# A change to a kernel

A Trainium2 kernel in raw Bass. Each change is traced through the code before it is run; then its result is given, and at the end why.

## The inputs

The reference program's inputs, by name, type and shape:

~~~text
x: float32 [1, 256, 512]
ctx_2048: float32 [1, 4096, 512]
L0_xattn_wq: float32 [512, 512]
L0_xattn_bq: float32 [512]
L0_xattn_wkv: float32 [1024, 512]
L0_xattn_bkv: float32 [1024]
L0_xattn_wp: float32 [512, 512]
L0_xattn_bp: float32 [512]
L0_attn_weight_qkv: float32 [3072, 512]
L0_attn_weight_proj: float32 [512, 2048]
L0_ffn_w_gate_up: float32 [4096, 512]
L0_ffn_w_down: float32 [512, 2048]
~~~

## The kernel

This version passes the check below. Parts that the changes do not touch are left out, as marked.

~~~python
from contextlib import ExitStack
import numpy as np
import concourse.bass as bass
from concourse import mybir
F32 = mybir.dt.float32
F32R = mybir.dt.float32r
BF16 = mybir.dt.bfloat16
ALU = mybir.AluOpType
ACT = mybir.ActivationFunctionType
AX = mybir.AxisListType
P = 128
N = 256
NT = N // P
D = 512
KT = D // P
M = 4096
H = 16
# ... lines 18 to 26 stand in the diff
CW = 4 * N
XSCALE = float(DH) ** -0.5
NKV = 4
QPG = 4
HD = 128
SSCALE = float(HD) ** -0.5
MASKED = -3.0e38
BLOCKS = NT * (NT + 1) // 2
MAGIC = 12582912.0
QMAX = 127.0
QMIN_SCALE = 1e-8
EPS = 1e-5
CTX0 = 2
NCTX = M // D
SK = CTX0 + NCTX
SV = SK + 1
SQ0 = SK + 2
FF0 = SQ0 + 2 * NKV
FF_UNITS = 4
NSTREAM = FF0 + 3 * FF_UNITS
class Order:
    def __init__(self, eng, sem):
        self.eng, self.sem, self.base, self.n, self.start = eng, sem, 0, 0, 0
# ... lines 50 to 58 left out
def positive(value):
    return not isinstance(value, int) or value > 0
def wait(eng, sem, value):
    if positive(value):
        eng.wait_ge(sem, value)
def perceiver(nc, x_in, stream, wq_in, wp_in, bias_cols, bias_rows, out):
    with ExitStack() as ctx:
        def sem(name):
            return ctx.enter_context(nc.semaphore(name))
        def sb(name, shape, dt, scope=None):
            return (scope or ctx).enter_context(nc.sbuf_tensor(name, shape, dt))
# ... lines 70 to 103 left out
        with ExitStack() as ab:
            v_all = sb("v_all", [P, H, MT, DH], F32, ab)
# ... lines 106 to 111 left out
                sx_row = sb("sx_row", [P, N], F32, prep)
                in_q = sb("in_q", [P, NT, D], BF16, prep)
                in_t = sb("in_t", [P, KT, N], BF16, prep)
                w_amax = sb("w_amax", [P, KT], F32, prep)
                w_inv = sb("w_inv", [P, KT], F32, prep)
                wq_s = sb("wq_s", [P, KT], F32, prep)
                wp_s = sb("wp_s", [P, KT], F32, prep)
            k_stack = [sb("k_stack0", [P, M], F32R, ab)]
            q_max = [sb("q_max0", [P, N], F32R, ab)]
            q_stack = [sb("q_stack0", [P, N], F32R, ab)]
            q_max.append(sb("q_max1", [P, N], F32R, ab))
            q_stack.append(sb("q_stack1", [P, N], F32R, ab))
            v_head = [sb("v_head0", [P, MT, DH], F32, ab)]
            with ExitStack() as a:
                wkv_h, wkv_l = [], []
                for i in range(2):
                    wkv_h.append(sb(f"wkv_h{i}", [P, KT, D], F32R, a))
                    wkv_l.append(sb(f"wkv_l{i}", [P, KT, D], F32R, a))
                kh_buf = sb("kh_buf", [P, KT, D], F32R, a)
                kl_buf = sb("kl_buf", [P, KT, D], F32R, a)
            with ExitStack() as b:
                k_stack.append(sb("k_stack1", [P, M], F32R, b))
# ... lines 134 to 139 stand in the diff
            h_ring.append(sb("h_ring2", [P, KT, D], F32R, cd))
            l_ring.append(sb("l_ring2", [P, KT, D], F32R, cd))
            xt_h = sb("xt_h", [P, KT, N], F32R, cd)
            xt_l = sb("xt_l", [P, KT, N], F32R, cd)
            out_q = sb("out_q", [P, NT, D], BF16, cd)
            out_t = sb("out_t", [P, KT, N], BF16, cd)
            with ExitStack() as c:
                mask = sb("mask", [P, P], F32, c)
                mask_r = sb("mask_r", [P, P], F32R, c)
                ident_r = sb("ident_r", [P, P], F32R, c)
                kt_h = sb("kt_h", [P, NKV, N], F32R, c)
                kt_l = sb("kt_l", [P, NKV, N], F32R, c)
                vs_h = sb("vs_h", [P, NT, NKV * HD], F32R, c)
                vs_l = sb("vs_l", [P, NT, NKV * HD], F32R, c)
                vg_h = sb("vg_h", [P, NT, HD], F32R, c)
                vg_l = sb("vg_l", [P, NT, HD], F32R, c)
                qt_h = sb("qt_h", [P, QPG, N], F32R, c)
                qt_l = sb("qt_l", [P, QPG, N], F32R, c)
                probs = sb("probs", [P, 2, BLOCKS * P], F32, c)
                pt_h = sb("pt_h", [P, 2, BLOCKS * P], F32R, c)
                pt_l = sb("pt_l", [P, 2, BLOCKS * P], F32R, c)
                ot_h = sb("ot_h", [P, QPG, N], F32R, c)
# ... lines 162 to 167 left out
        ps = ctx.enter_context(nc.psum_tensor("ps", [P, 8, 512], F32))
        def bank(i):
            return ps[:, i, :]
# ... lines 171 to 176 left out
        f_loaded = [sem(f"f_loaded{i}") for i in range(3)]
        h_ready, l_ready = sem("h_ready"), sem("l_ready")
        piece_loaded = [sem(f"piece_loaded{kt}") for kt in range(KT)]
        piece_h, piece_l, wv_loaded = sem("piece_h"), sem("piece_l"), sem("wv_loaded")
        x_loaded, rows_loaded, w_loaded = sem("x_loaded"), sem("rows_loaded"), [sem("w_loaded0"), sem("w_loaded1")]
        biases_loaded = sem("biases_loaded")
        w_used = sem("w_used")
        consts_ready = sem("consts_ready")
        pool_order, dve_order = sem("pool_order"), sem("dve_order")
        dve_order_b, dve_order_c = sem("dve_order_b"), sem("dve_order_c")
        var_ready, rstd_ready = sem("var_ready"), sem("rstd_ready")
        quant_ready, tr_done, tr_evac = sem("quant_ready"), sem("tr_done"), sem("tr_evac")
        diag_ready, row_done, row_evac = sem("diag_ready"), sem("row_done"), sem("row_evac")
        q_done, qh_ready, ql_ready = sem("q_done"), sem("qh_ready"), sem("ql_ready")
        q_stored = sem("q_stored")
        v_done, v_evac = sem("v_done"), sem("v_evac")
        k_done, kh_evac, kl_evac = sem("k_done"), sem("kh_evac"), sem("kl_evac")
        k_stored = [sem(f"k_stored{g}") for g in range(KT)]
        ks_loaded = [[sem(f"ks_loaded{i}_{half}") for half in range(2)] for i in range(2)]
        qm_loaded = [sem(f"qm_loaded{i}") for i in range(2)]
        qs_loaded = [sem(f"qs_loaded{i}") for i in range(2)]
        k0_loaded = sem("k0_loaded")
# ... lines 199 to 204 stand in the diff
        ot_evac, merge_done, o_done = sem("ot_evac"), sem("merge_done"), sem("o_done")
        proj_done = sem("proj_done")
        xhat_ready, xt_done, xth_ready, xtl_ready = sem("xhat_ready"), sem("xt_done"), sem("xth_ready"), sem("xtl_ready")
        mask_ready = sem("mask_ready")
        lin_done, linh_ready, linl_ready = sem("lin_done"), sem("linh_ready"), sem("linl_ready")
        sc_done, bias_ready, inv_ready = sem("sc_done"), sem("bias_ready"), sem("inv_ready")
        mask_rounded = sem("mask_rounded")
        pe_ready, pn_ready = sem("pe_ready"), sem("pn_ready")
        pt_done, pth_ready, ptl_ready = sem("pt_done"), sem("pth_ready"), sem("ptl_ready")
        vg_ready, av_done, oth_ready, otl_ready = sem("vg_ready"), sem("av_done"), sem("oth_ready"), sem("otl_ready")
        pp_done = sem("pp_done")
        gu_done, gate_ready, hid_ready = sem("gu_done"), sem("gate_ready"), sem("hid_ready")
        hth_ready, htl_ready = sem("hth_ready"), sem("htl_ready")
        down_done, down_added, out_stored = sem("down_done"), sem("down_added"), sem("out_stored")
        block = ctx.enter_context(nc.Block())
        def slot(s):
            return s % 2 if s < FF0 else (s - FF0 + 2) % 3
        def uses(s):
            return sum(slot(r) == slot(s) for r in range(CTX0 + 1, s + 1))
        def load(sp, s, which):
            sp.dma_start(f_ring[which][:], stream[s]).then_inc(f_loaded[which], 16)
        def high(act, s, which, loads):
# ... lines 227 to 234 left out
        def key_bank(c, g):
            return bank(g if isinstance(c, int) and c == 0 else g % 2)
        def value_bank(c, mt):
            return bank((4 if isinstance(c, int) and c == 0 else 2) + mt % 2)
# ... lines 239 to 259 left out
        def quantize(order, values, biggest, scale, inverse, tiles):
# ... lines 261 to 263 left out
            for t in range(tiles):
                order.step(nc.vector.tensor_scalar(values[:, t, :], values[:, t, :], inverse[:, t:t + 1],
                                                   MAGIC, ALU.mult, ALU.add))
            order.step(nc.vector.tensor_scalar(values, values, MAGIC, QMAX, ALU.subtract, ALU.min))
        def scales(order, biggest, scale, inverse):
            order.step(nc.vector.tensor_scalar(scale, biggest, 1.0 / QMAX, QMIN_SCALE, ALU.mult, ALU.max))
            order.step(nc.vector.reciprocal(inverse, scale))
        def quantize_tokens(order, values, tok_q, heads_maxima=None):
            order.step(nc.vector.tensor_reduce(amax[:], values[:] if heads_maxima is None else heads_maxima[:],
                                               axis=AX.X, op=ALU.max, apply_absolute_value=True))
            scales(order, amax[:], tok_s[:], tok_inv[:])
            for t in range(NT):
                order.step(nc.vector.tensor_scalar(values[:, t, :], values[:, t, :], tok_inv[:, t:t + 1],
                                                   MAGIC, ALU.mult, ALU.add))
                order.step(nc.vector.tensor_scalar(values[:, t, :], values[:, t, :], MAGIC, QMAX,
                                                   ALU.subtract, ALU.min))
                nc.vector.tensor_scalar_max(tok_q[:, t, :], values[:, t, :], -QMAX).then_inc(quant_ready, 1)
        def transpose_tokens(t, tok_q):
            to = bank(4 + t).bitcast(BF16).rearrange("p (k n) -> p k n", n=P)
            for kt in range(KT):
                last = nc.tensor.transpose(to[:, kt, :], tok_q[:, t, kt * P:(kt + 1) * P], ident_b[:])
            return last
# ... lines 286 to 294 stand in the diff
            return isinstance(u, int) and u == FF_UNITS - 1
        def needs_third(u):
            return not isinstance(u, int) or u + 2 < FF_UNITS
        @block.sync
        def _(sp):
            for kt in range(KT):
                sp.dma_start(wkv_raw[:, 0, kt, :], stream[0][:, kt, :]).then_inc(piece_loaded[kt], 16)
                sp.dma_start(f_ring[0][:, kt, :], stream[CTX0][:, kt, :]).then_inc(piece_loaded[kt], 16)
            sp.dma_start(wkv_raw[:, 1], stream[1]).then_inc(wv_loaded, 16)
            load(sp, CTX0 + 1, 1)
            sp.wait_ge(l_ready, CTX0)
            load(sp, CTX0 + 2, 0)
            def load_wp(half):
                sp.wait_ge(w_used, half + 1)
                sp.dma_start((o_all, w_raw)[half][:], wp_in.rearrange("(o p) i -> p o i", p=P)[
                    :, 2 * half:2 * half + 2, :]).then_inc(w_loaded[half], 16)
            def store_q():
                for g in range(KT):
                    sp.wait_ge(qh_ready, g + 1)
                    sp.dma_start(qh_dram[g * P:(g + 1) * P, :], qh_buf[:, g, :]).then_inc(q_stored, 16)
                    sp.wait_ge(ql_ready, g + 1)
                    sp.dma_start(ql_dram[g * P:(g + 1) * P, :], ql_buf[:, g, :]).then_inc(q_stored, 16)
# ... lines 317 to 329 left out
            def context_chunk(i, k):
                c = 2 * i + k
                last = isinstance(i, int) and c == NCTX - 1
                if k == 0 and not (isinstance(i, int) and i == 0):
                    load_k0(i - 1)
                for g in range(KT):
                    if k == 1 and g == 0 and not (isinstance(i, int) and i == 0):
# ... lines 337 to 343 left out
                    if isinstance(i, int) and c == 1 and g < 2:
# ... lines 345 to 372 left out
            def load_head_after(h, p):
                if not (isinstance(h, int) and h == 0):
# ... lines 375 to 383 left out
            with sp.Fori(0, H // 2 - 2) as i:
                load_head_after(2 * i + 1, 1)
                load_head_after(2 * i + 2, 0)
            load_head_after(H - 3, 1)
            sp.wait_ge(pv_done, 8 * (H - 2))
            load_v(1, H - 1)
# ... lines 390 to 395 left out
            sp.wait_ge(o_done, NT * H)
# ... lines 397 to 408 left out
        @block.gpsimd
        def _(pool):
            order = Order(pool, pool_order)
            def inverse_roots(nth):
                for t in range(NT):
                    pool.wait_ge(var_ready, NT * nth + t + 1)
                    nc.gpsimd.tensor_tensor(rstd[:, t:t + 1], var_eps[:, t:t + 1], minus_half[:, t:t + 1],
                                            ALU.pow).then_inc(rstd_ready, 1)
            order.step(nc.gpsimd.memset(minus_half[:], -0.5))
            for tile in (ident, ident_b):
                order.step(nc.gpsimd.memset(tile[:], 0.0))
            nc.gpsimd.memset(ones[:], 1.0).then_inc(consts_ready, 1)
            for tile in (ident, ident_b):
                nc.gpsimd.affine_select(out=tile[:], in_=tile[:], compare_op=ALU.not_equal, fill=1.0, base=0,
                                        pattern=[[-1, P]], channel_multiplier=1).then_inc(consts_ready, 1)
            nc.gpsimd.memset(ones_col[:], 1.0).then_inc(ones_set, 1)
            inverse_roots(0)
            pool.wait_ge(ql_ready, KT)
            pool.wait_ge(ones_set, 1)
            nc.gpsimd.memset(k_stack[0][SPLIT_ROWS:P, :].bitcast(F32), 1.0).then_inc(ones_set, 1)
            pool.wait_ge(k_done, KT * NCTX)
            pool.wait_ge(ones_set, 2)
# ... lines 431 to 443 stand in the diff
                sum_chunks(h, h)
            with pool.Fori(1, H // 2 - 1) as i:
                sum_chunks(2 * i, 0)
                sum_chunks(2 * i + 1, 1)
            sum_chunks(H - 2, 0)
            pool.wait_ge(o_done, NT * H)
            order.step(nc.gpsimd.memset(mask[:], 0.0))
            nc.gpsimd.affine_select(out=mask[:], in_=mask[:], compare_op=ALU.is_ge, fill=MASKED, base=0,
                                    pattern=[[-1, P]], channel_multiplier=1).then_inc(mask_ready, 1)
            inverse_roots(1)
            pool.wait_ge(linl_ready, 4)
            def copy_group(g):
                wait(pool, av_done, 4 * g)
                nc.gpsimd.tensor_copy(vg_h[:], vs_h[:, :, bass.ts(g, HD)].bitcast(F32)).then_inc(vg_ready, 1)
                nc.gpsimd.tensor_copy(vg_l[:], vs_l[:, :, bass.ts(g, HD)].bitcast(F32)).then_inc(vg_ready, 1)
            def low_part(s, w):
                pool.wait_ge(h_ready, s + 1)
                nc.gpsimd.tensor_tensor(l_ring[w][:], f_ring[w][:], h_ring[w][:].bitcast(F32),
                                        ALU.subtract).then_inc(l_ready, 1)
            copy_group(0)
            with pool.Fori(0, NKV - 1) as g:
                low_part(2 * g + SQ0 + 2, 0)
# ... lines 466 to 470 left out
        def _(act):
# ... lines 472 to 495 left out
            def context_chunk(i, k):
                c = 2 * i + k
                first, second = (isinstance(i, int) and c == n for n in range(2))
# ... lines 499 to 504 left out
                for g in range(KT):
                    act.wait_ge(k_done, 4 * c + g + 1)
                    wait(act, k_stored[g], 32 * c)
# ... lines 508 to 512 left out
                    evacuate_tokens(0, in_t)
                    evacuate_transposed(3, (5, 6), wq_t)
                for mt in range(4):
                    if second and mt == 3:
                        evacuate_transposed(4, (7, 4), wp_t)
                    act.wait_ge(v_done, 4 * c + mt + 1)
                    nc.scalar.copy(v_all[:, :, 4 * c + mt, :],
                                   value_bank(c, mt).rearrange("p (h d) -> p h d", d=DH)).then_inc(v_evac, 1)
                if second:
                    act.wait_ge(row_done, 1)
                    nc.scalar.copy(swp_row[:], bank(5)).then_inc(row_evac, 1)
                    act.wait_ge(row_done, 2)
                    nc.scalar.copy(sx_row[:], bank(6)[:, 0:N]).then_inc(row_evac, 1)
            context_chunk(0, 0)
            context_chunk(0, 1)
            with act.Fori(1, NCTX // 2) as i:
                context_chunk(i, 0)
                context_chunk(i, 1)
            def evacuate_output(h):
                act.wait_ge(sums_used, h + 1)
                nc.scalar.copy(o_t[:], bank(7)).then_inc(ot_evac, 1)
            def maximum_row(h, p):
                act.wait_ge(mrow_done, h + 1)
# ... lines 536 to 548 stand in the diff
            exponentials(0, first=True)
            maximum_row(1, 1)
            with act.Fori(0, H // 2 - 1) as i:
                exponentials(2 * i + 1)
                maximum_row(2 * i + 2, 0)
                exponentials(2 * i + 2)
                maximum_row(2 * i + 3, 1)
            exponentials(H - 1)
            evacuate_output(H - 1)
            evacuate_tokens(4, out_t)
            high(act, SV, 1, uses(SV))
            def normalized_high(nth):
                for u in range(2):
                    act.wait_ge(xt_done, 2 * nth + u + 1)
                    nc.scalar.copy(xt_h[:, 2 * u:2 * u + 2, :].rearrange("p k n -> p (k n)"),
                                   bank(6 + u)).then_inc(xth_ready, 1)
            def flat(ap):
                return ap.rearrange("p a n -> p (a n)")
            normalized_high(0)
            for u in range(2):
                act.wait_ge(lin_done, 1 + u)
                nc.scalar.copy(flat(kt_h[:, 2 * u:2 * u + 2, :]), bank(4 + u)).then_inc(linh_ready, 1)
            high(act, SQ0, 0, uses(SQ0))
# ... lines 572 to 581 left out
            def exponential(j, g):
                wait(act, pt_done, 4 * g + j - 1)
# ... lines 584 to 593 left out
            def group(g):
                first, more = isinstance(g, int) and g == 0, not is_last(g)
                def transposed_high(j):
                    act.wait_ge(pt_done, 4 * g + j + 1)
                    wait(act, av_done, 4 * g + j - 1)
# ... lines 599 to 617 left out
                wait(act, pp_done, NT * g)
# ... lines 619 to 662 left out
            def silu(u, v):
                act.wait_ge(gu_done, 4 * u + 2 * v + 1)
                wait(act, hid_ready, 2 * u + v - 1)
                nc.scalar.activation(gate[:, v, :], bank(v), ACT.Silu).then_inc(gate_ready, 1)
            def hidden_high(u, v):
                act.wait_ge(hid_ready, 2 * u + v + 1)
                if v == 0:
                    wait(act, down_done, NT * u)
# ... lines 671 to 693 left out
        def _(dve):
# ... lines 695 to 717 left out
            def split_queries():
                dve.wait_ge(row_evac, 2)
                for g in range(KT):
# ... lines 721 to 725 left out
                    nc.vector.tensor_scalar(qh_buf[:, g, :].bitcast(F32R), q_f, biases[:, g:g + 1], None,
                                            ALU.add).then_inc(qh_ready, 1)
                    dve.wait_ge(qh_ready, g + 1)
                    nc.vector.scalar_tensor_tensor(out=ql_buf[:, g, :].bitcast(F32R), in0=q_f, scalar=biases[:, g:g + 1],
                                                   in1=qh_buf[:, g, :], op0=ALU.add,
                                                   op1=ALU.subtract).then_inc(ql_ready, 1)
                    dve.wait_ge(ql_ready, g + 1)
            def k_low(c, g):
                dve.wait_ge(kh_evac, 4 * c + g + 1)
                nc.vector.scalar_tensor_tensor(out=kl_buf[:, g, :], in0=key_bank(c, g),
                                               scalar=biases[:, KT + g:KT + g + 1],
                                               in1=kh_buf[:, g, :].bitcast(F32), op0=ALU.add,
# ... lines 738 to 760 left out
            for t in range(NT):
                order.step(nc.vector.tensor_tensor(x_cur[:, t, :], x_cur[:, t, :], bp_row[:], ALU.add))
            weight_and_token_rows()
            split_queries()
            def first_maxima(first, last, mc0=0):
                for j in range(first, last):
                    dve.wait_ge(max_done, 2 * mc0 + j + 1)
                    nc.vector.reduce_max(m_part[:, mc0 + j // NT, j % NT:j % NT + 1], bank(4 + j % 2),
                                         AX.X).then_inc(max_read, 1)
            def chunk_maxima(h, first, last):
                for j in range(first, last):
                    dve.wait_ge(max_done, 16 * h + j + 1)
                    nc.vector.reduce_max(m_part[:, j // NT, j % NT:j % NT + 1], maximum_bank(j),
                                         AX.X).then_inc(max_read, 1)
# ... lines 775 to 787 left out
            def negate_maximum(h):
                dve.wait_ge(max_read, 16 * h + 16)
                order.step(nc.vector.tensor_reduce(neg_m[:], m_part[:].rearrange("p c t -> p t c"), axis=AX.X,
                                                   op=ALU.max, negate=True))
                order.step(nc.vector.tensor_reduce(neg_hl[:, :, 0].bitcast(F32R),
                                                   m_part[:].rearrange("p c t -> p t c"), axis=AX.X, op=ALU.max,
                                                   negate=True))
                for t in range(NT):
                    nc.vector.tensor_scalar(neg_hl[:, t, 1:2], neg_m[:, t:t + 1], neg_hl[:, t, 0:1], None,
                                            ALU.subtract).then_inc(negm_ready, 1)
            def normalize_output(h):
                dve.wait_ge(merge_done, h + 1)
                groups = merge_bank().rearrange("p (u g d) -> p u d g", u=2 * NT, d=DH)
                added = merge_bank()[:, N:N + NT * DH].rearrange("p (t d) -> p t d", t=NT)
                order.step(nc.vector.tensor_reduce(den[:], groups[:, NT:2 * NT, 0, :], axis=AX.X, op=ALU.add))
                order.step(nc.vector.tensor_reduce(added, groups[:, 0:NT, :, :], axis=AX.X, op=ALU.add))
                order.step(nc.vector.reciprocal(r_den[:], den[:]))
                for t in range(NT):
                    nc.vector.scalar_tensor_tensor(out=o_all[:, t, bass.ts(h, DH)], in0=added[:, t, :],
                                                   scalar=r_den[:, t:t + 1], in1=bv_row[:, bass.ts(h, DH)],
                                                   op0=ALU.mult, op1=ALU.add).then_inc(o_done, 1)
            def output_maximum(part, first, last):
                dve.wait_ge(o_done, NT * last)
                order.step(nc.vector.tensor_reduce(a_part[:, :, part], o_all[:, :, first * DH:last * DH], axis=AX.X,
# ... lines 812 to 825 stand in the diff
                head(2 * i + 1)
                head(2 * i + 2)
                order.leave(4, H // 2 - 2)
            head(H - 3)
            head(H - 2, after=False)
# ... lines 831 to 842 stand in the diff
            output_maximum(1, H - 2, H - 1)
            for n in range(2, NSUMS):
                add_last(n)
            normalize_output(H - 1)
            output_maximum(2, H - 1, H)
            quantize_tokens(order, o_all, out_q, a_part)
            for t in range(NT):
                dve.wait_ge(proj_done, t + 1)
                order.step(nc.vector.scalar_tensor_tensor(out=x_hat[:, t, :], in0=bank(t), scalar=tok_s[:, t:t + 1],
                                                          in1=swp_row[:], op0=ALU.mult, op1=ALU.mult))
                order.step(nc.vector.tensor_tensor(x_cur[:, t, :], x_cur[:, t, :], x_hat[:, t, :], ALU.add))
                row_statistics(order, t)
            normalize_rows(dve, 1)
            def flat(ap):
                return ap.rearrange("p a n -> p (a n)")
            def low_of(to, whole, high_part, done):
                nc.vector.tensor_tensor(to, whole, high_part.bitcast(F32), ALU.subtract).then_inc(done, 1)
            def normalized_low(nth):
                for u in range(2):
                    dve.wait_ge(xth_ready, 2 * nth + u + 1)
                    low_of(flat(xt_l[:, 2 * u:2 * u + 2, :]), bank(6 + u), flat(xt_h[:, 2 * u:2 * u + 2, :]),
                           xtl_ready)
# ... lines 865 to 889 left out
            def invert(j, g):
                dve.wait_ge(pe_ready, 8 * g + 2 * j + 2)
                wait(dve, pn_ready, 8 * g + 2 * j - 2)
                nc.vector.reciprocal(s_inv[:, j % 2, :], s_sum[:, j % 2, :]).then_inc(inv_ready, 1)
            def group(g):
                first, more = isinstance(g, int) and g == 0, not is_last(g)
# ... lines 896 to 937 left out
            for t in range(NT):
                dve.wait_ge(pp_done, NT * (NKV - 1) + t + 1)
                order.step(nc.vector.tensor_tensor(x_cur[:, t, :], x_cur[:, t, :], bank(6 + t), ALU.add))
# ... lines 941 to 972 left out
            for t in range(NT):
                dve.wait_ge(down_done, NT * (FF_UNITS - 1) + t + 1)
                nc.vector.tensor_tensor(x_cur[:, t, :], x_cur[:, t, :], bank(4 + t), ALU.add).then_inc(down_added, 1)
        @block.tensor
        def _(pe):
# ... lines 978 to 1004 left out
            def project_queries():
                pe.wait_ge(diag_ready, KT)
                nc.tensor.matmul(bank(5), ones[:], diag[:].rearrange("p a n -> p (a n)"), start=True,
                                 stop=True).then_inc(row_done, 1)
                pe.wait_ge(diag_ready, KT + NT)
                nc.tensor.matmul(bank(6)[:, 0:N], ones[:], diag[:, 0:NT, :].rearrange("p a n -> p (a n)"),
                                 start=True, stop=True).then_inc(row_done, 1)
                pe.wait_ge(tr_evac, 6)
                for g in range(KT):
                    to = bank(7 if g < 2 else 4)[:, (g % 2) * N:(g % 2 + 1) * N]
                    for kt in range(KT):
                        last = nc.tensor.matmul(to, wq_t[:, kt, at128(g)], in_t[:, kt, :], start=kt == 0,
                                                stop=kt == KT - 1)
                    if g % 2 == 1:
                        last.then_inc(q_done, 1)
            def first_maximum_tile(j, k_at, read):
                wait(pe, max_read, read)
                nc.tensor.matmul(bank(4 + j % 2), q_max[0][0:SPLIT_ROWS, at128(j % NT)],
                                 k_stack[0][0:SPLIT_ROWS, k_at], start=True, stop=True).then_inc(max_done, 1)
            def maxima(h, p, loads, first, last):
                for j in range(first, last):
                    if j == 0:
                        pe.wait_ge(qm_loaded[p], 48 * loads)
# ... lines 1028 to 1040 stand in the diff
            def context_chunk(i, k):
                c = 2 * i + k
                first, second, last_one = (isinstance(i, int) and c == n for n in (0, 1, NCTX - 1))
                if not first:
                    split_chunk(c + CTX0)
                def key_block(g, kt):
                    return three_pass(key_bank(c, g), wkv_h[0][:, kt, at128(g)], wkv_l[0][:, kt, at128(g)],
                                      h_ring[k][:, kt, :], l_ring[k][:, kt, :], kt == 0, kt == KT - 1)
                if first:
                    for kt in range(KT):
                        wait_piece(pe, kt, piece_h, h_ready, 2)
                        wait_piece(pe, kt, piece_l, l_ready, 2)
                        for g in range(KT):
                            last = key_block(g, kt)
                            if kt == KT - 1:
                                last.then_inc(k_done, 1)
                else:
                    for g in range(KT):
                        wait(pe, kl_evac, 4 * c + g - 1)
                        for kt in range(KT):
                            last = key_block(g, kt)
                        last.then_inc(k_done, 1)
                if first:
# ... lines 1064 to 1067 left out
                for mt in range(4):
                    if second and mt == 3:
                        transpose_wp()
                    wait(pe, v_evac, 4 * c + mt - 1)
# ... lines 1072 to 1077 left out
                            pe.wait_ge(qm_loaded[0], 48)
                            pe.wait_ge(k0_loaded, 48 * i)
                            pe.wait_ge(ql_ready, KT)
                        first_maximum_tile(mt, bass.ts(2 * i - 2 + mt // NT, D), 0 if mt < 2 else 4 * i - 5 + mt)
                    if last_one and mt in (1, 2):
                        pe.wait_ge(k0_loaded, 48 * 4)
                        for j in (10 + 2 * mt, 11 + 2 * mt):
                            first_maximum_tile(j, slice(j // NT * D, (j // NT + 1) * D), j - 1)
                    if last_one and mt == 3:
                        maxima(1, 1, 1, 0, 2)
                if k == 1 and not second:
                    pe.wait_ge(max_read, 4 * i)
                if second:
                    project_queries()
            pe.wait_ge(consts_ready, 3)
            keep_busy(10, 7)
            context_chunk(0, 0)
            context_chunk(0, 1)
            with nc.tensor.Fori(1, NCTX // 2 - 1) as i:
                context_chunk(i, 0)
                context_chunk(i, 1)
            context_chunk(NCTX // 2 - 1, 0)
# ... lines 1100 to 1106 stand in the diff
                last.then_inc(mrow_done, 1)
# ... lines 1108 to 1114 stand in the diff
            def scores(h, p, loads, c):
                if c == 0:
                    pe.wait_ge(mrow_ready, h + 1)
                    pe.wait_ge(qs_loaded[p], 48 * loads)
                if isinstance(h, int) and 8 * h + c == 1:
                    pe.wait_ge(v_evac, MT)
                wait(pe, exp_done, 8 * h + c - 1)
                for k in range(4):
                    last = nc.tensor.matmul(ps[:, 2 * (c % 2) + k // 2, (k % 2) * N:(k % 2 + 1) * N],
                                            k_stack[p][0:SPLIT_ROWS + MAX_ROWS, at128(4 * c + k)],
                                            q_stack[p][0:SPLIT_ROWS + MAX_ROWS, :], start=True, stop=True)
                last.then_inc(s_done, 1)
            def values(h, p, loads, c):
                pe.wait_ge(exp_done, 8 * h + c + 1)
                if c == 0:
                    pe.wait_ge(vh_loaded[p], 16 * loads)
                    wait(pe, ot_evac, h)
# ... lines 1132 to 1138 stand in the diff
                pe.wait_ge(sums_done, NSUMS * h + NSUMS)
                denominators(p_sum[:, p, :]).then_inc(sums_used, 1)
            def denominators(probabilities):
                for k in range(4):
                    last = nc.tensor.matmul(bank(7)[k * DH:(k + 1) * DH, N:2 * N], ones_col[:],
                                            probabilities[:, k * N:(k + 1) * N], start=False, stop=False,
                                            skip_group_check=True)
                return last
            def head(h, p, loads, next_loads, after_loads, first=False):
                def next_maxima(start, end):
                    maxima(h + 1, 1 - p, next_loads, start, end)
                def score(c):
# ... lines 1151 to 1181 stand in the diff
                if after_loads is not None:
                    maxima(h + 2, p, after_loads, 2, 3)
            def last_head(h, p, loads):
                for i in range(4):
                    scores(h, p, loads, 2 * i)
                    scores(h, p, loads, 2 * i + 1)
                    if i == 0:
                        summed_denominators(h - 1, 1 - p)
                    if i == 2:
                        merge(h - 1, last_two=True)
                    if i > 0:
                        values(h, p, loads, 2 * i - 2)
                        values(h, p, loads, 2 * i - 1)
                for c in (CHUNKS - 2, CHUNKS - 1):
                    values(h, p, loads, c)
                summed_denominators(h, p)
            maximum_rows(0)
            pe.wait_ge(ones_set, 3)
            maxima(1, 1, 1, 2, 3)
            head(0, 0, 1, 1, 2, first=True)
            with nc.tensor.Fori(0, H // 2 - 2) as i:
                head(2 * i + 1, 1, i + 1, i + 2, i + 2)
                head(2 * i + 2, 0, i + 2, i + 2, i + 3)
            head(H - 3, 1, H // 2 - 1, H // 2, H // 2)
            head(H - 2, 0, H // 2, H // 2, None)
            last_head(H - 1, 1, H // 2)
            pe.wait_ge(o_done, NT * (H - 1))
            keep_busy(2, 3)
            merge(H - 1, last_two=True)
            for t in range(NT):
                keep_busy(2 if t else 10, 3)
                pe.wait_ge(quant_ready, NT + t + 1)
                transpose_tokens(t, out_q).then_inc(tr_done, 1)
            keep_busy(2, 3)
            for t in range(NT):
                pe.wait_ge(tr_evac, 7 + t)
                for kt in range(KT):
                    last = nc.tensor.matmul(bank(t), out_t[:, kt, at128(t)], wp_t[:, kt, :], start=kt == 0,
                                            stop=kt == KT - 1)
                last.then_inc(proj_done, 1)
            def transpose_normalized(nth):
                keep_busy(16 if nth == 1 else 10, 3)
                for t in range(NT):
                    pe.wait_ge(xhat_ready, NT * nth + t + 1)
                    for kt in range(KT):
                        last = nc.tensor.transpose(
                            bank(6 + kt // 2)[:, (kt % 2) * N + t * P:(kt % 2) * N + (t + 1) * P],
                            x_hat[:, t, at128(kt)], ident[:])
                        if t == NT - 1 and kt % 2 == 1:
                            last.then_inc(xt_done, 1)
                keep_busy(3, 3)
            def project_to_columns(w, u, to, after_norm=None):
                for v in range(2):
                    whole = to[:, v * N:(v + 1) * N]
                    if after_norm is not None and v == 0:
                        for kt in range(KT):
                            if kt % 2 == 0:
                                pe.wait_ge(xth_ready, 2 * after_norm + kt // 2 + 1)
                            for part in (h_ring, l_ring):
                                nc.tensor.matmul(whole, part[w][:, kt, at128(2 * u)], xt_h[:, kt, :],
                                                 start=kt == 0 and part is h_ring, stop=False)
# ... lines 1243 to 1268 left out
            def scores(j, g):
                pe.wait_ge(linl_ready, 2 * g + 5 + j // 2)
                wait(pe, pe_ready, 8 * g + 2 * j - 2)
                if isinstance(g, int) and g == 0 and j == 0:
# ... lines 1273 to 1280 left out
            def group(g):
                first, more = isinstance(g, int) and g == 0, not is_last(g)
# ... lines 1283 to 1287 left out
                def transpose_probs(j):
                    pe.wait_ge(pn_ready, 8 * g + 2 * j + 2)
                    wait(pe, ptl_ready, 4 * g + j)
# ... lines 1291 to 1294 left out
                def values(j):
                    pe.wait_ge(ptl_ready, 4 * g + j + 1)
                    wait(pe, otl_ready, 4 * g + j)
# ... lines 1298 to 1363 left out
            def gate_and_up(u, v, s, w, after_norm=None):
                split_chunk(s)
                wait(pe, hid_ready, 2 * u + v - 1)
                for q in range(2):
                    project_to_columns(w, q, bank(2 * q + v), after_norm if q == 0 else None).then_inc(gu_done, 1)
            def unit(u):
# ... lines 1370 to 1374 left out
                for half in range(2):
                    pe.wait_ge(htl_ready, 2 * u + half + 1)
                    for t in range(NT):
                        for kt in (2 * half, 2 * half + 1):
                            last = three_pass(bank(4 + t), ht_h[:, kt, at128(t)], ht_l[:, kt, at128(t)],
                                              h_ring[w][:, kt, :], l_ring[w][:, kt, :],
                                              isinstance(u, int) and u == 0 and kt == 0,
# ... lines 1382 to 1437 left out
~~~

## The check

Each version is built for the chip and then run in the instruction-level simulator with its race detector on. The run must end, and the outputs must be finite and agree with the reference within bounds. A version can fail by a data race, a semaphore race, a deadlock, NaN or inf, wrong values, a read of memory that it has not written, or a refusal by the build. The simulator fills memory that was never written with NaN and refuses most reads of bytes that still belong to an earlier tile.

## Change 1, to the kernel above

~~~diff
--- before.py
+++ after.py
@@ -18,9 +18,10 @@
 DH = D // H
 HPG = P // DH
 SPLIT_ROWS = 3 * DH
-SUM_CHUNKS = (0, 1, 2, 4, 5, 6)
+SUM_CHUNKS = (0, 1, 3, 4, 5, 6)
+IN_SUM = SUM_CHUNKS + (2,)
 NSUMS = len(SUM_CHUNKS) - 1
-SUMS_BEFORE = (-2, -1, 0, None, 1, 1, 2, None)
+SUMS_BEFORE = (-2, -1, 0, None, 1, 1, None, None)
 MAX_ROWS = 2
 MT = M // P
 CHUNKS = MT // 4
@@ -134,6 +135,7 @@
                 p_ring = sb("p_ring", [P, 4, CW], F32, b)
                 v_head.append(sb("v_head1", [P, MT, DH], F32, b))
                 p_sum = sb("p_sum", [P, 2, CW], F32, b)
+                p_pair = sb("p_pair", [P, CW], F32, b)
                 o_t = sb("o_t", [P, 2 * N], F32, b)
         with ExitStack() as cd:
             f_ring.append(sb("f_ring2", [P, KT, D], F32, cd))
@@ -199,6 +201,7 @@
         ones_set = sem("ones_set")
         vh_loaded = [sem(f"vh_loaded{i}") for i in range(2)]
         sums_done, sums_used = sem("sums_done"), sem("sums_used")
+        pair_done = sem("pair_done")
         max_done, max_read = sem("max_done"), sem("max_read")
         negm_ready, mrow_done, mrow_ready = sem("negm_ready"), sem("mrow_done"), sem("mrow_ready")
         s_done, exp_done, pv_done = sem("s_done"), sem("exp_done"), sem("pv_done")
@@ -286,9 +289,9 @@
         def maximum_row_bank():
             return bank(5)[SPLIT_ROWS:SPLIT_ROWS + MAX_ROWS, 0:N]
         def merge_bank():
-            return bank(5)
+            return bank(6)
         def maximum_bank(j):
-            return bank((6, 4, 6)[j] if j < 3 else 4 + j % 3)
+            return bank((5, 4, 6)[j] if j < 3 else 4 + j % 3)
         def is_last(g):
             return isinstance(g, int) and g == NKV - 1
         def is_last_unit(u):
@@ -431,13 +434,17 @@
             nc.gpsimd.memset(k_stack[1][SPLIT_ROWS:P, :].bitcast(F32), 1.0).then_inc(ones_set, 1)
             def sum_chunks(h, p):
                 for n, c in enumerate(SUM_CHUNKS[1:]):
-                    pool.wait_ge(exp_done, 8 * h + c + 1)
+                    if c == 3:
+                        pool.wait_ge(pair_done, h + 1)
+                    else:
+                        pool.wait_ge(exp_done, 8 * h + c + 1)
                     if n == 0:
                         wait(pool, sums_used, h - 1)
                     else:
                         pool.wait_ge(sums_done, NSUMS * h + n)
                     nc.gpsimd.tensor_tensor(p_sum[:, p, :], p_ring[:, 0, :] if n == 0 else p_sum[:, p, :],
-                                            p_ring[:, c % 4, :], ALU.add).then_inc(sums_done, 1)
+                                            p_pair[:] if c == 3 else p_ring[:, c % 4, :],
+                                            ALU.add).then_inc(sums_done, 1)
             for g in range(KT):
                 pool.wait_ge(k_stored[g], 32 * NCTX)
             for h in range(2):
@@ -536,13 +543,15 @@
                 nc.scalar.copy(q_stack[p][SPLIT_ROWS:SPLIT_ROWS + MAX_ROWS, :], maximum_row_bank()).then_inc(mrow_ready, 1)
             def exponentials(h, first=False):
                 for c in range(CHUNKS):
-                    if c == 2 and not first:
+                    if c == 3 and not first:
                         evacuate_output(h - 1)
                     act.wait_ge(s_done, 8 * h + c + 1)
                     wait(act, pv_done, 8 * h + c - 3)
                     summed = SUMS_BEFORE[c]
                     if summed is not None:
                         wait(act, sums_done, NSUMS * h + summed)
+                    elif c >= 6:
+                        act.wait_ge(pair_done, h + 1)
                     nc.scalar.activation(p_ring[:, c % 4, :], ps[:, 2 * (c % 2):2 * (c % 2) + 2, :].rearrange(
                         "p b n -> p (b n)"), ACT.Exp, scale=XSCALE).then_inc(exp_done, 1)
             maximum_row(0, 0)
@@ -812,14 +821,22 @@
                                                    op=ALU.max, apply_absolute_value=True))
             negate_maximum(0)
             chunk_maxima(1, 0, 3)
+            def add_pair(h):
+                dve.wait_ge(exp_done, 8 * h + 4)
+                wait(dve, sums_done, NSUMS * (h - 1) + 2)
+                nc.vector.tensor_tensor(p_pair[:], p_ring[:, 2, :], p_ring[:, 3, :], ALU.add).then_inc(pair_done, 1)
             def head(h, after=True):
                 first = isinstance(h, int) and h == 0
-                chunk_maxima(h + 1, 3, 16)
+                chunk_maxima(h + 1, 3, 11)
+                add_pair(h)
+                chunk_maxima(h + 1, 11, 16)
                 negate_maximum(h + 1)
+                if after:
+                    chunk_maxima(h + 2, 0, 1)
                 if not first:
                     normalize_output(h - 1)
                 if after:
-                    chunk_maxima(h + 2, 0, 3)
+                    chunk_maxima(h + 2, 1, 3)
             head(0)
             with dve.Fori(0, H // 2 - 2) as i:
                 order.enter(4, i, 10)
@@ -831,12 +848,17 @@
             output_maximum(0, 0, H - 2)
             def add_last(n):
                 h, c = H - 1, SUM_CHUNKS[n + 1]
-                dve.wait_ge(exp_done, 8 * h + c + 1)
+                if c == 3:
+                    add_pair(h)
+                    dve.wait_ge(pair_done, h + 1)
+                else:
+                    dve.wait_ge(exp_done, 8 * h + c + 1)
                 if n == 0:
                     dve.wait_ge(sums_used, h - 1)
                 dve.wait_ge(sums_done, NSUMS * h + n)
                 nc.vector.tensor_tensor(p_sum[:, 1, :], p_ring[:, 0, :] if n == 0 else p_sum[:, 1, :],
-                                        p_ring[:, c % 4, :], ALU.add).then_inc(sums_done, 1)
+                                        p_pair[:] if c == 3 else p_ring[:, c % 4, :],
+                                        ALU.add).then_inc(sums_done, 1)
             add_last(0)
             add_last(1)
             normalize_output(H - 2)
@@ -1028,13 +1050,15 @@
                     if j % 8 == 0:
                         pe.wait_ge(ks_loaded[p][j // 8], 48 * (loads - 1 + p))
                     if j == 0:
-                        pe.wait_ge(max_read, 16 * h - 1)
+                        pe.wait_ge(max_read, 16 * h - 2)
                     elif j == 1:
                         pe.wait_ge(max_read, 16 * h)
+                    elif j == 2:
+                        wait(pe, o_done, NT * (h - 2))
                     elif j == 4:
                         pe.wait_ge(mrow_ready, h)
                     else:
-                        pe.wait_ge(max_read, 16 * h + (j - 1 if j in (2, 3) else j - 2))
+                        pe.wait_ge(max_read, 16 * h + (j - 1 if j == 3 else j - 2))
                     nc.tensor.matmul(maximum_bank(j), q_max[p][0:SPLIT_ROWS, at128(j % NT)],
                                      k_stack[p][0:SPLIT_ROWS, j // NT * D:(j // NT + 1) * D],
                                      start=True, stop=True).then_inc(max_done, 1)
@@ -1100,7 +1124,8 @@
             context_chunk(NCTX // 2 - 1, 1)
             def maximum_rows(h):
                 pe.wait_ge(negm_ready, NT * h + NT)
-                wait(pe, o_done, NT * (h - 1))
+                if not (isinstance(h, int) and h == H - 1):
+                    pe.wait_ge(max_read, 16 * h + 17)
                 for t in range(NT):
                     last = nc.tensor.matmul(maximum_row_bank()[:, at128(t)], neg_hl[:, t, :], ident[:],
                                             start=True, stop=True)
@@ -1108,7 +1133,7 @@
             def merge(h, last_two=False):
                 pe.wait_ge(ot_evac, h + 1)
                 if not last_two:
-                    pe.wait_ge(max_read, 16 * (h + 2) + 14)
+                    pe.wait_ge(max_read, 16 * (h + 2) + 15)
                 for t in range(2 * NT):
                     last = nc.tensor.transpose(merge_bank()[:, at128(t)], o_t[:, at128(t)], ident[:])
                 last.then_inc(merge_done, 1)
@@ -1132,7 +1157,7 @@
                 for k in range(4):
                     last = nc.tensor.matmul(bank(7)[k * DH:(k + 1) * DH, 0:N], v_head[p][:, 4 * c + k, :],
                                             p_ring[:, c % 4, k * N:(k + 1) * N], start=c == 0, stop=c == CHUNKS - 1)
-                if c not in SUM_CHUNKS:
+                if c not in IN_SUM:
                     last = denominators(p_ring[:, c % 4, :])
                 last.then_inc(pv_done, 1)
             def summed_denominators(h, p):
@@ -1151,31 +1176,34 @@
                     scores(h, p, loads, c)
                 def value(c):
                     values(h, p, loads, c)
-                next_maxima(3, 4)
                 score(0)
-                next_maxima(4, 5)
+                next_maxima(3, 5)
                 score(1)
                 next_maxima(5, 7)
+                score(2)
+                next_maxima(7, 8)
+                score(3)
+                next_maxima(8, 10)
                 if not first:
                     summed_denominators(h - 1, 1 - p)
-                next_maxima(7, 8)
-                score(2)
-                score(3)
-                next_maxima(8, 11)
-                for c in range(3):
+                next_maxima(10, 11)
+                score(4)
+                next_maxima(11, 12)
+                score(5)
+                next_maxima(12, 14)
+                for c in range(4):
                     value(c)
-                next_maxima(11, 12)
-                score(4)
-                next_maxima(12, 14)
-                score(5)
-                next_maxima(14, 16)
+                next_maxima(14, 15)
                 score(6)
+                next_maxima(15, 16)
+                if after_loads is not None:
+                    maxima(h + 2, p, after_loads, 0, 1)
+                score(7)
                 if not first:
                     merge(h - 1)
-                score(7)
                 if after_loads is not None:
-                    maxima(h + 2, p, after_loads, 0, 2)
-                for c in range(3, 7):
+                    maxima(h + 2, p, after_loads, 1, 2)
+                for c in range(4, 7):
                     value(c)
                 maximum_rows(h + 1)
                 value(7)
~~~

### Trace

1. The hunks in order.
 - Constants: SUM_CHUNKS becomes (0,1,3,4,5,6), IN_SUM adds 2, and SUMS_BEFORE[6] goes from 2 to None. NSUMS stays 5.
 - New SBUF buffer `p_pair` [P, CW] F32 in scope b, 4096 bytes per partition.
 - New semaphore `pair_done`.
 - `merge_bank` moves from bank 5 to 6; `maximum_bank(0)` moves from 6 to 5.
 - Pool `sum_chunks`: the step for c=3 waits `pair_done` and reads `p_pair`.
 - Act `exponentials`: `evacuate_output` moves to c=3; c=6 and 7 wait `pair_done`.
 - Vector: `add_pair`, reordered `head`, and `add_last` for the last head.
 - Tensor: waits in `maxima`, `maximum_rows` and `merge`; `values` uses IN_SUM; `head` is reordered.

2. Sum coverage. The steps n=0..4 use c=1,3,4,5,6, where c=3 adds `p_pair` = chunk 2 + chunk 3. The sum holds 0..6, and chunk 7 goes through `denominators`, as `c not in IN_SUM` is true for 7 only. Each chunk counts once. The old sum was 0,1,2,4,5,6, with 3 and 7 direct.

3. Can `p_ring` be overwritten early? Chunk c overwrites slot c%4, last held by c-4.
 - c=4 (slot 0): SUMS_BEFORE None at index 3, 1 at 4; sums_done ≥ 5h+1 means chunks 0 and 1 were read. c=5 also waits 1.
 - c=6, 7 (slots 2, 3): `pair_done` ≥ h+1, both read.
 - c=0 (slot 0): 5h-2 = 5(h-1)+3, step n=2 (chunk 4) done. c=1: 5h-1, chunk 5 done. c=2: 5h, chunk 6 done.
 - c=3 (slot 3 held chunk 7): only `values` reads it, and `pv_done` ≥ 8h+0 covers it.
 The `pv_done` wait 8h+c-3 covers the value matmul of c-4. The ring is closed.

4. Can `p_pair` be overwritten before Pool reads it? `add_pair(h)` waits sums_done ≥ 5(h-1)+2, which is step n=1 of head h-1, the `p_pair` step. For h=0 the value is -3, so no wait is issued. For the last head `add_pair(15)` needs 72, satisfied by Pool's head 14. It closes, and `p_pair` is written before Pool's read by `pair_done`. The vector reads need exp_done ≥ 8h+4, which is chunk 3.

5. Last head on Vector. `add_last(0)`: sums_done ≥ 75, exp chunk 1. `add_last(1)`: c=3, `add_pair`, then `pair_done` ≥ 16, then sums_done ≥ 76. Same-engine read-after-write is thus guarded. Act c=6 of head 15 needs pair_done 16, given before `normalize_output(14)`. Fine.

6. PE order in `head(h)` against Act. `scores(c)` waits exp_done ≥ 8h+c-1, so chunk c-2's exp is done. score(5) needs exp 3 (exp_done 8h+4). Act's c=3 for a non-first head first does `evacuate_output(h-1)`, needing sums_used ≥ h, given by PE's `summed_denominators(h-1)`, placed after score(3) and before score(4). It needs sums_done ≥ 5h: Pool chunk 6 of head h-1. Available. score(4) needs exp 2; fine. Then exp 4 waits pv_done ≥ 8h+1, value(0), which comes after score(5): score(5) needs only exp 3. Next value(0) waits ot_evac ≥ h, met by Act at c=3. score(6) needs exp 4: value(0..3) precede it. value(3) needs exp 3. score(7) needs exp 5. exp 6 needs pair_done, pv 8h+3. No cycle yet.

7. Vector side against PE. Vector: maxima 3..10 of h+1, `add_pair(h)` needing exp 3, maxima 11..15. PE's `maxima` j waits max_read ≥ 16(h+1)+j-2, so j=11 needs the read of 8; j=12 needs 9+1 reads, j index through 9; j=13 needs reads through 10, all before add_pair. With maxima 11, 12, 13 issued before value(0), j=13 waits for 16(h+1)+11 reads, given before `add_pair`. score(5) follows j=11 and needs exp 3, which needs score(3) and evacuate. j=14 needs read 11, after add_pair, which needs exp 3. Closes; add_pair's sums_done wait is for head h-1.

8. Head tail. Vector: `negate_maximum(h+1)`, then `chunk_maxima(h+2,0,1)`, `normalize_output(h-1)` (merge_done ≥ h), then `chunk_maxima(h+2,1,3)`. PE: `maxima(h+2,0,1)`, score(7), merge(h-1) waiting max_read ≥ 16(h+1)+15, `maxima(h+2,1,2)`, values 4..6, `maximum_rows(h+1)`, value(7), then `maxima(h+2,2,3)`.
 - j=0 of h+2 waits max_read ≥ 16(h+2)-2: reads through 13 of head h+1. Bank 5 was last used by j=13 (4+13%3=5). Correct.
 - j=1 (bank 4) waits 16(h+2): j=15 is 4+0=4. Correct.
 - merge (bank 6) waits 16(h+1)+15: j=14 is 4+2=6. Correct; its `ot_evac` ≥ h is met at c=3.
 - j=2 (bank 6) waits o_done ≥ NT·h, head h-1 normalised, which leaves bank 6 read. Correct. In `maxima` the argument is h+2, so NT*(h+2-2). For the pre-loop `maxima(1,1,1,2,3)` the value is negative and `wait` skips it.
 - `maximum_rows(h+1)` (bank 5) waits negm_ready and max_read ≥ 16(h+1)+17 = the read of j=0 of h+2. Bank 5 is then free.
 - j=3 (bank 4) waits 16H+2: read of j=1. Correct. j=4 (bank 5) waits mrow_ready. j=5 (bank 6) waits read of j=2. Correct.

9. Start of the run. `maxima(1,1,1,0,2)` runs in the last context chunk: j=0 waits max_read ≥ 14 into bank 5, and head 0 maxima use bank 4+j%2, so j=13 is bank 5 and j=15 is bank 5 too. Is bank 5 overwritten before head 0's read of j=15? First maxima of mt=1 and 2 are j=12..15; j=15 targets bank 5. With max_read ≥ 14 only reads of j=0..13 are done, so the read of j=15 is pending. The old j=0 went to bank 6 at 15. Then j=1 to bank 4 needs reads through j=15 under 16.

10. Can any other line order that? `maxima(1,1,1,0,2)` at mt==3 follows `first_maximum_tile(15, ..., 14)` on PE in order, and that tile itself waits max_read ≥ 14. So j=0's wait at 14 is already met, and the PE issues j=0 into bank 5 after tile 15 wrote bank 5. Between them lie the value block for mt=2 or 3 and `wait(pe, v_evac, 4c+mt-1)`. The order inside the mt body matters: lines 1072 to 1077 are left out. The value matmuls of mt=3 and v_evac ≥ 4c+2 order Act only, not the Vector read of j=15. qm_loaded[1] and ks_loaded[1][0] are DMA waits set far earlier or gated by other things; neither is a Vector read of tile 15. The left-out load lines could hardly wait on that read while tile data of head 1 is loaded from DRAM.

11. Does the read of j=15 happen before anyway? `first_maxima` on Vector waits max_done ≥ 16, then reduces bank 5 and raises max_read to 16. j=0 of head 1 writes bank 5 with max_read possibly 14 or 15. The Trainium skill on PSUM states that a TensorE write and a VectorE read of one bank and quadrant at once raise a collision, with no arbitration by the hardware. Data overwritten would also corrupt head 0's maximum for tile 1.

12. The rule in later heads hides this: there j=13 is the last use of bank 5, so 16h-2 is right for h ≥ 2. For h=1 the previous head's banks alternate 4 and 5, and 15 also sits in bank 5. `maximum_rows(0)` waits max_read ≥ 17 and negm, so that one is fine, and pre-loop j=2 into bank 6 needs only Act's `row_evac` history and lies after `maximum_rows(0)`.

13. Space: growth is 4096 bytes in scope b; the total cannot be formed from the printed lines. Remaining semaphores look monotone with single writers: `pair_done` is raised by Vector only.

14. Weighing: the steady state closes, and the riskiest access, `p_ring` reuse, closes by `pair_done`. The start does not: head 1's tile 0 writes bank 5 with a wait of 14 while head 0's tile 15 in bank 5 is unread until 16. The race detector is expected to flag a PE write unordered with a Vector read.

Verdict before the run: it fails with a data race (chance of passing: 9 in 100).

### Result

The version failed with a data race.

~~~text
PsumBankConflict: PSUM bank conflict (core 0): PE WRITE(ps) and the earlier DVE READ(ps) both use PSUM bank 5, partitions 0-31, and nothing orders them: the earlier instruction is DVE instruction #130 and engine PE is only synchronized with DVE instructions through #128.
Prior Instruction I-1801 : DVE TensorReduce wait:S[max_done]>=16 out=[dt.float32@m_part_set+15:[[16, 128], [1, 1]]] in=[dt.float32@ps_set+2560:[[4096, 128], [1, 512]]] op=AluOpType.max axis=AxisListType.X  update:S[max_read]++1
Current Instruction I-3398 :  PE Matmult wait:S[max_read]>=14 out=[dt.float32@ps_set+2560:[[4096, 128], [1, 512]]] in=[dt.float32r@k_stack1_set:[[4096, 96], [1, 512]], dt.float32r@q_max1_set:[[256, 96], [1, 128]]] start_tensor_calc=True stop_tensor_calc=True tile_size=(128, 128) tile_position=(0, 0)  update:S[max_done]++1
~~~

## Trying a fix

Steps 9 to 11 found it: DVE #130 is tile 15's read in bank 5, while PE's wait of 14 covers #128. Head 1 needs 16. Likewise merge(H - 2) in bank 6 lacks normalize_output(H - 3): maximum_rows lost that o_done wait, and no later j == 2 restores it.

~~~diff
--- before.py
+++ after.py
@@ -1051,5 +1051,5 @@
                         pe.wait_ge(ks_loaded[p][j // 8], 48 * (loads - 1 + p))
                     if j == 0:
-                        pe.wait_ge(max_read, 16 * h - 2)
+                        pe.wait_ge(max_read, 16 * h - (0 if isinstance(h, int) and h == 1 else 2))
                     elif j == 1:
                         pe.wait_ge(max_read, 16 * h)
@@ -1135,4 +1135,6 @@
                 if not last_two:
                     pe.wait_ge(max_read, 16 * (h + 2) + 15)
+                else:
+                    pe.wait_ge(o_done, NT * h)
                 for t in range(2 * NT):
                     last = nc.tensor.transpose(merge_bank()[:, at128(t)], o_t[:, at128(t)], ident[:])
~~~

Head 1's first tile now waits for all 16 reads, which j == 1 already required. The last two merges wait for the previous normalization; its merge was issued earlier, so no cycle forms. The main risk is the left-out loads: maxima(h + 2, p, after_loads, 0, 1) now precedes score(7), and a load gated by that score would deadlock. The unseen space total is another, smaller risk. A pass is more likely. Chance of passing: 82 in 100.

The patched version passed the check.

The run confirms that with these two waits the whole check passes, on the simulator and not on a chip. The `16 * h` wait cures the reported race; it gives up only tile 0's start before the last two reads. The `merge` wait was not run alone, so its need rests on the code. For head H - 1 it repeats the `o_done` wait before `keep_busy(2, 3)`. `maximum_rows(H - 1)` could hold it instead.

## Why change 1 failed

The deciding rule is from the Trainium skill's PSUM page: a TensorE write and a VectorE read of one bank and quadrant at once raise a collision error and may return wrong data. A chip could therefore be harmed too; how often they would overlap is not run. Before the change, tile 1's wait for all reads came ahead of every later write to bank 5.

The trace in hindsight. The verdict and its reason were right. Steps 9 and 10 decided it and hold; the result settles step 10's doubt, since the left-out lines and load waits do not order that read. Its "could hardly wait on that read" was a guess.

Step 13's "single writers" is false for `sums_done`: Pool raises it for heads 0 to 14 and Vector raises it for head 15 in `add_last`. That does no harm, because each `add_last` first waits for the previous count.

One omission: step 8 tests `merge` only as `head` calls it, where it has its `max_read` wait. In `last_head`, `merge(h - 1, last_two=True)` waits only for `ot_evac` before writing bank 6, which `normalize_output(13)` may still use. `maximum_rows(15)` formerly waited for an `o_done` of 28, heads 0 to 13. The patched version supplies that count in `merge`. No run had the first race cured and this wait absent, so the second race is read from the code and was never reported.

To carry over. When a change moves tiles between PSUM banks and retunes a wait count, recompute the first and the last trip apart from the loop: the first may follow another bank rotation, so the last read of the reused bank has a different number, and the last may lack a wait that the loop supplies.
